# A change to a kernel

A Trainium2 kernel in Tile for eight cores. Each change is traced through the code before it is run; then its result is given, and at the end why.

## The inputs

From the reference program:

~~~python
kernel_name = 'mk_vit_tower_d1_tok_img1024_r4_5ddfb6'
~~~

The reference program's inputs, by name, type and shape, before any split over the cores:

~~~text
x: bfloat16 [128, 3, 224, 224]
L0_tok_W: bfloat16 [256, 768]
L0_tok_b: bfloat16 [256]
L0_attn_w_lqkv: bfloat16 [128, 384]
L0_attn_b_lqkv: bfloat16 [384]
L0_attn_w_gqkv: bfloat16 [128, 384]
L0_attn_b_gqkv: bfloat16 [384]
L0_attn_w_comp: bfloat16 [1024, 256]
L0_attn_b_comp: bfloat16 [256]
L0_attn_w_lproj: bfloat16 [128, 128]
L0_attn_b_lproj: bfloat16 [128]
L0_attn_w_gproj: bfloat16 [128, 128]
L0_attn_b_gproj: bfloat16 [128]
L0_attn_w_gate: bfloat16 [256, 2]
L0_attn_b_gate: bfloat16 [2]
L0_ffn_w_gate: bfloat16 [1024, 256]
L0_ffn_w_up: bfloat16 [1024, 256]
L0_ffn_w_down: bfloat16 [256, 1024]
~~~

## The kernel

This version passes the check below.

~~~python
import numpy as np
import ml_dtypes
import concourse.bass as bass
from concourse import mybir
from concourse.libnrt import (
    PhysicalAddress,
    get_dma_mask_from_physical,
    logical_to_physical_core_id,
)
F32 = mybir.dt.float32
BF16 = mybir.dt.bfloat16
FP16 = mybir.dt.float16
ACT = mybir.ActivationFunctionType
OP = mybir.AluOpType
AX = mybir.AxisListType.X
NIMG = 16
NTOK = 3136
NT = 25
BIG = -1.0e30
MAGIC = 1536.0
EPS_LN = 1e-5
def input_shard_spec():
    return {"x": (("core_a", "core_b", "hbm"), None, None, None)}
BOUNDS = {"l": (0, 32, 64, 96, 128, 160, 192, 193, 194, 195, 196), "g": (0, 25, 49, 74, 98, 123, 147, 172, 196)}
SELW = 240
SPLIT = {"l": (96, 128), "g": (98, 98)}
def _consts():
    n = np.arange(196)
    q, k = n[:, None], n[None, :]
    sel = np.zeros((128, SELW), np.float32)
    for g in range(4):
        for i in range(32):
            sel[32 * g + i, 104 + i] = 1.0
    bparts, boff = [sel], SELW
    kl = np.zeros((128, 128), np.float32)
    for g in range(4):
        for r in range(11):
            kl[r, 32 * g + 16 + r] = 1.0
    vm = np.ones((128, 4), np.float32)
    vm[0:60, 1] = 0.0
    hparts = [np.eye(128, dtype=np.float32), kl, vm]
    info = {}
    for name in ("l", "g"):
        bounds = BOUNDS[name]
        nblk = len(bounds) - 1
        blk = np.searchsorted(np.array(bounds), n, side="right") - 1
        qr = np.zeros((128, 196), np.float32)
        for i in range(nblk):
            qr[1 + i] = blk == i
        qr[32] = 1.0
        if name == "l":
            M = k > q
            BM = blk[None, :] > blk[:, None]
        else:
            img = n // 49
            diff = img[None, :] != img[:, None]
            M = diff | (k > q)
            BM = diff | (blk[None, :] > blk[:, None])
        kr = np.zeros((128, 196), np.float32)
        kr[0] = 1.0
        for i in range(nblk):
            kr[1 + i] = np.where(BM[bounds[i]], -30000.0, 0.0)
        hparts += [qr, kr]
        R = M & ~BM
        strips = []
        for swap in range(2):
            lst = []
            cut = bounds.index(SPLIT[name][swap])
            for rng in (range(0, cut), range(cut, nblk)):
                ent = []
                for b in rng:
                    lo, hi = bounds[b], bounds[b + 1]
                    if hi - lo == 1:
                        continue
                    blkm = R[lo:hi, lo:hi]
                    assert R[lo:hi].sum() == blkm.sum()
                    a = np.zeros((32, hi - lo), np.float32)
                    a[:hi - lo] = np.where(blkm.T if swap else blkm, BIG, 0.0)
                    bparts.append(np.tile(np.concatenate([a, a], axis=1), (4, 1)))
                    ent.append((lo, hi, boff))
                    boff += 2 * (hi - lo)
                lst.append(ent)
            strips.append(lst)
        info[name] = strips
    cb = np.concatenate(bparts, axis=1).astype(ml_dtypes.bfloat16)
    ch = np.concatenate(hparts, axis=1).astype(np.float16)
    return cb, ch, info
def kernel(tc, ins, outs):
    from contextlib import ExitStack
    with ExitStack() as es:
        _body(tc, ins, outs, es)
def _body(tc, ins, outs, es):
    from contextlib import ExitStack
    nc = tc.nc
    x = ins["x"]
    out = outs[0][:, :, :].rearrange("b n c -> (b n) c")
    V, S, G, P = nc.vector, nc.scalar, nc.gpsimd, nc.tensor
    pid = nc.sync.partition_id()
    cb, ch, minfo = _consts()
    cbd = nc.inline_tensor(cb, name="kconstb")
    chd = nc.inline_tensor(ch, name="kconsth")
    const = es.enter_context(tc.tile_pool(name="const", bufs=1))
    work = es.enter_context(tc.tile_pool(name="work", bufs=2))
    small = es.enter_context(tc.tile_pool(name="small", bufs=4))
    sc = es.enter_context(tc.tile_pool(name="sc", bufs=3, space=bass.MemoryType.PSUM))
    mm = es.enter_context(tc.tile_pool(name="mm", bufs=2, space=bass.MemoryType.PSUM))
    def mmt(dt=F32, n=512):
        return mm.tile([128, n], dt, name="mmt", tag="mm")
    def sct():
        return sc.tile([128, 2, 512], F32, name="sct", tag="sc")
    ctb = const.tile([128, cb.shape[1]], BF16, name="ctb")
    cth = const.tile([128, ch.shape[1]], FP16, name="cth")
    wraw = const.tile([128, 2, 768], BF16, name="wraw")
    nc.sync.dma_start(out=wraw[:], in_=ins["L0_tok_W"][:, :].rearrange("(n p) d -> p n d", p=128))
    nc.sync.dma_start(out=cth[:], in_=chd[:, :])
    sel = ctb[:, 0:SELW]
    ident16 = cth[:, 0:128]
    kl = cth[:, 128:256]
    qrow = {"l": cth[:, 260:456], "g": cth[:, 652:848]}
    krow = {"l": cth[:, 456:652], "g": cth[:, 848:1044]}
    vmask = const.tile([128, 2], F32, name="vmask")
    V.tensor_copy(out=vmask[:], in_=cth[:, 256:258])
    identb = const.tile([128, 128], BF16, name="identb")
    V.tensor_copy(out=identb[:], in_=ident16)
    ones = const.tile([128, 128], BF16, name="ones")
    V.memset(ones[:], 1.0)
    ones16 = const.tile([128, 128], FP16, name="ones16")
    V.memset(ones16[:], 1.0)
    onesf = const.tile([128, 128], F32, name="onesf")
    V.memset(onesf[:], 1.0)
    mhalf = const.tile([128, 4], F32, name="mhalf")
    V.memset(mhalf[:], -0.5)
    h = const.tile([128, NT, 256], F32, name="h")
    xT = const.tile([128, 2, NTOK], FP16, name="xT")
    OT = const.tile([128, NTOK], FP16, name="OT")
    OgT = const.tile([128, NTOK], FP16, name="OgT")
    segs = [(4 * k, min(4 * k + 4, NT)) for k in range(7)]
    SEGROWS = 20
    xes = ExitStack()
    xpool = xes.enter_context(tc.tile_pool(name="xpool", bufs=1))
    wtok = xpool.tile([128, 16, 256], BF16, name="wtok")
    NXB = 3
    xbufs = [xpool.tile([128, SEGROWS * 224], BF16, name=f"xs{k}") for k in range(NXB)]
    btok = small.tile([128, 2], BF16, name="btok")
    nc.sync.dma_start(out=btok[:], in_=ins["L0_tok_b"][:].rearrange("(n p) -> p n", p=128))
    def fill(k, p0, eng):
        t = xbufs[k]
        if eng is G:
            G.memset(t[p0:p0 + 32, :], 1.0)
        else:
            V.memset(t[p0:p0 + 32, :], 0.0)
            V.memset(t[p0:p0 + 32, :].rearrange("p (t j) -> p t j", j=16)[:, :, 0:1], 1.0)
    fill(0, 32, V)
    fill(0, 96, G)
    stg = xpool.tile([128, 8, 2, 2, 64], BF16, name="stg")
    G.memset(stg[:, :, :, :, 48:64], 0.0)
    def load_seg(s):
        t0, t1 = segs[s]
        xs = xbufs[s % NXB]
        base = []
        for half in range(2):
            a0, a1 = t0 + 2 * half, min(t0 + 2 * half + 2, t1)
            if a0 >= a1:
                continue
            r0, r1 = 128 * a0 // 14, -(-min(128 * a1, NTOK) // 14)
            base.append(14 * r0)
            r = r0
            while r < r1:
                b, nh = divmod(r, 14)
                e = min(r1, (b + 1) * 14)
                n = e - r
                for c in range(3):
                    src = x[b, c, :, :].rearrange("(nh i) w -> i nh w", i=16)[:, nh:nh + n, :]
                    d0 = (r - r0) * 224
                    p0 = 64 * half + 16 * c
                    nc.sync.dma_start(out=xs[p0:p0 + 16, d0:d0 + n * 224].rearrange("p (r w) -> p r w", w=224), in_=src)
                r = e
        return xs, base
    loads = {0: load_seg(0)}
    nc.sync.dma_start(out=ctb[:], in_=cbd[:, :])
    def prep_tok():
        for hf in range(2):
            for dup in range(2):
                for n in range(2):
                    src = wraw[:, n, :].rearrange("p (c j) -> p j c", j=16)[:, 8 * hf:8 * hf + 8, :]
                    V.tensor_copy(out=stg[:, :, n, dup, 0:48], in_=src)
            for dup in range(2):
                if hf == 0:
                    V.tensor_copy(out=stg[:, 0, :, dup, 48], in_=btok[:])
                else:
                    V.memset(stg[:, 0, :, dup, 48:49], 0.0)
            for j4 in range(2 * hf, 2 * hf + 2):
                ps = mmt(BF16, 1024)
                for jj in range(4):
                    for n in range(2):
                        P.transpose(ps[:, jj * 256 + n * 128:jj * 256 + n * 128 + 128], stg[:, 4 * (j4 % 2) + jj, n, :, :].rearrange("p s c -> p (s c)"), identb[:])
                psv = ps[:, :].rearrange("p (j o) -> p j o", j=4)
                S.copy(out=wtok[0:64, 4 * j4:4 * j4 + 4, :], in_=psv[0:64])
                V.tensor_copy(out=wtok[64:128, 4 * j4:4 * j4 + 4, :], in_=psv[64:128])
        fill(1, 32, V)
        fill(1, 96, G)
        fill(2, 32, V)
        fill(2, 96, G)
    def rstd_of(mv, nb, np_):
        rs = small.tile([128, 4], F32, name="rs")
        ve = small.tile([128, 4], F32, name="ve")
        G.tensor_scalar_add(ve[:np_, :nb], mv[:np_, :nb, 1], EPS_LN)
        G.tensor_tensor(out=rs[:np_, :nb], in0=ve[:np_, :nb], in1=mhalf[:np_, :nb], op=OP.pow)
        ng = small.tile([128, 4], F32, name="ng")
        G.tensor_scalar_mul(ng[:np_, :nb], mv[:np_, :nb, 0], -1.0)
        nm = small.tile([128, 4], F32, name="nm")
        G.tensor_tensor(out=nm[:np_, :nb], in0=ng[:np_, :nb], in1=rs[:np_, :nb], op=OP.mult)
        return rs, nm
    def tokw(i):
        return min(128, NTOK - 128 * i)
    seg_done = [False] * 7
    def seg_job(s):
        t0, t1 = segs[s]
        xs, base = loads[s]
        mv = small.tile([128, 4, 2], F32, name="mv1")
        ps = sct()
        nb = t1 - t0
        for q in range(min(2, nb)):
            for j in range(16):
                for half in range(2):
                    i = t0 + 2 * half + q
                    if i >= t1:
                        continue
                    w = tokw(i)
                    kk = 64
                    off = 16 * (128 * i - base[half])
                    p0 = 64 * half
                    lhs = xs[p0:p0 + kk, off:off + 16 * w].rearrange("p (t j) -> p t j", j=16)[:, :, j]
                    P.matmul(ps[:w, half, q * 256:(q + 1) * 256], lhs, wtok[p0:p0 + kk, j, :], start=(j == 0), stop=(j == 15))
                if j % 4 == 3 and j < 15:
                    yield
            if q == 0:
                yield
        yield
        if s + NXB < 7:
            loads[s + NXB] = load_seg(s + NXB)
        w0 = tokw(t0)
        for i in range(t0, t1):
            q, half = (i - t0) % 2, (i - t0) // 2
            st = small.tile([128, 6], F32, name="st")
            V.bn_stats(out=st[:w0, :], in_=ps[:w0, half, q * 256:(q + 1) * 256])
            V.bn_aggr(out=mv[:w0, i - t0, :], in_=st[:w0, :])
        if nb == 4:
            S.copy(out=h[:, t0:t1, :].rearrange("p (a q) c -> p a (q c)", a=2), in_=ps[:])
        else:
            S.copy(out=h[:w0, t0, :], in_=ps[:w0, 0, 0:256])
        rs, nm = rstd_of(mv, nb, w0)
        xns = []
        for i in range(t0, t1):
            w = tokw(i)
            xn = work.tile([128, 256], FP16, name="xn1", bufs=8)
            G.tensor_scalar(out=xn[:w, :], in0=h[:w, i, :], scalar1=rs[:w, i - t0:i - t0 + 1], scalar2=nm[:w, i - t0:i - t0 + 1], op0=OP.mult, op1=OP.add)
            xns.append(xn)
        for _ in range(8):
            yield
        pst = mmt(FP16, 1024)
        psv = pst[:].rearrange("p (c k) -> p c k", c=2)
        tot = 0
        for i in range(t0, t1):
            w = tokw(i)
            xn = xns[i - t0]
            for c in range(2):
                P.transpose(psv[:, c, tot:tot + w], xn[:w, c * 128:(c + 1) * 128], ident16[:w, :w])
            tot += w
        S.copy(out=xT[:, :, 128 * t0:128 * t0 + tot], in_=psv[:, :, :tot])
        seg_done[s] = True
        yield
    prep_tok()
    for s in range(1, NXB):
        loads[s] = load_seg(s)
    def attn_weights(wname, bname, tag):
        raw = const.tile([128, 384], BF16, name="raw" + tag)
        nc.sync.dma_start(out=raw[:], in_=ins[wname][:, :])
        wq = const.tile([128, 256], BF16, name="wq" + tag)
        wk = const.tile([128, 256], BF16, name="wk" + tag)
        V.memset(wq[:], 0.0)
        V.memset(wk[:], 0.0)
        v8 = lambda t: t.rearrange("p (h d) -> p h d", d=16)
        p8 = lambda t: t.rearrange("p (h d) -> p h d", d=32)[:, :, 0:16]
        V.tensor_scalar_mul(p8(wq[:]), v8(raw[:, 0:128]), 0.25)
        V.tensor_copy(out=p8(wk[:]), in_=v8(raw[:, 128:256]))
        br = const.tile([1, 384], BF16, name="br" + tag)
        nc.sync.dma_start(out=br[:], in_=ins[bname][:].unsqueeze(0))
        row = const.tile([1, 256], BF16, name="brow" + tag)
        V.memset(row[:], 0.0)
        V.tensor_scalar_mul(p8(row[:]), v8(br[:, 0:128]), 0.25)
        ps = mmt()
        P.matmul(ps[:, 0:1], br[:, 256:384], ones[0:1, 0:1], start=True, stop=True)
        bias = const.tile([128, 1], F32, name="bias" + tag)
        V.tensor_copy(out=bias[:], in_=ps[:, 0:1])
        klq = const.tile([128, 2, 128], FP16, name="klq" + tag)
        for t in range(2):
            V.tensor_copy(out=klq[:, t, :], in_=kl)
            V.tensor_copy(out=klq[32:33, t, :], in_=row[:, t * 128:(t + 1) * 128])
        return dict(wq=wq, wk=wk, wv=raw[:, 256:384], bv=bias[:, 0:1], klq=klq, qr=qrow[tag], kr=krow[tag], strips=minfo[tag])
    wl = attn_weights("L0_attn_w_lqkv", "L0_attn_b_lqkv", "l")
    wg_ = attn_weights("L0_attn_w_gqkv", "L0_attn_b_gqkv", "g")
    wcomp = const.tile([128, 8, 128], BF16, name="wcomp")
    nc.sync.dma_start(out=wcomp[:], in_=ins["L0_attn_w_comp"][:, 128:256].rearrange("(n p) c -> p n c", p=128))
    bcr = const.tile([1, 128], BF16, name="bcr")
    nc.sync.dma_start(out=bcr[:], in_=ins["L0_attn_b_comp"][128:256].unsqueeze(0))
    ps = mmt()
    P.matmul(ps[:, 0:1], bcr[:], ones[0:1, 0:1], start=True, stop=True)
    bcomp = const.tile([128, 1], F32, name="bcomp")
    V.tensor_copy(out=bcomp[:], in_=ps[:, 0:1])
    wgb = const.tile([128, 256, 2], BF16, name="wgb")
    nc.sync.dma_start(out=wgb[:], in_=ins["L0_attn_w_gate"][:, :].unsqueeze(0).to_broadcast([128, 256, 2]))
    wgd = const.tile([128, 256], F32, name="wgd")
    V.tensor_sub(out=wgd[:], in0=wgb[:, :, 0], in1=wgb[:, :, 1])
    bgb = const.tile([128, 2], BF16, name="bgb")
    nc.sync.dma_start(out=bgb[:], in_=ins["L0_attn_b_gate"][:].unsqueeze(0).to_broadcast([128, 2]))
    hbg = const.tile([128, 1], F32, name="hbg")
    V.tensor_sub(out=hbg[:], in0=bgb[:, 0:1], in1=bgb[:, 1:2])
    V.tensor_scalar_mul(hbg[:], hbg[:], 0.5)
    bm = const.tile([128, 257], FP16, name="bm")
    V.memset(bm[:], 0.0)
    brow = const.tile([1, 257], F32, name="browp")
    dlc = const.tile([1, 2], F32, name="dlc")
    def proj_weights(k, wname, bname, tag):
        wst = work.tile([128, 128], BF16, name="wst", bufs=1)
        nc.sync.dma_start(out=wst[:], in_=ins[wname][:, :])
        wp = const.tile([128, 129], FP16, name="wp" + tag)
        o0, fc = (1, 0) if k else (0, 128)
        wd = wgd[:, k * 128:(k + 1) * 128]
        V.tensor_copy(out=wp[:, o0:o0 + 128], in_=wst[:])
        tmp = work.tile([128, 128], F32, name="foldtmp")
        V.tensor_tensor(out=tmp[:], in0=wst[:], in1=wd, op=OP.mult)
        fs = small.tile([128, 1], F32, name="fs")
        V.tensor_reduce(out=fs[:], in_=tmp[:], axis=AX, op=OP.add)
        V.tensor_copy(out=wp[:, fc:fc + 1], in_=fs[:])
        bp = const.tile([1, 128], BF16, name="bp" + tag)
        nc.sync.dma_start(out=bp[:], in_=ins[bname][:].unsqueeze(0))
        V.tensor_copy(out=brow[:, k * 128:k * 128 + 128], in_=bp[:])
        tmp2 = work.tile([1, 128], F32, name="foldtmp2")
        V.tensor_tensor(out=tmp2[:], in0=bp[:], in1=wd[0:1, :], op=OP.mult)
        V.tensor_reduce(out=dlc[:, k:k + 1], in_=tmp2[:], axis=AX, op=OP.add)
        return wp
    wpl = proj_weights(0, "L0_attn_w_lproj", "L0_attn_b_lproj", "l")
    wpg = proj_weights(1, "L0_attn_w_gproj", "L0_attn_b_gproj", "g")
    V.tensor_tensor(out=brow[:, 256:257], in0=dlc[:, 0:1], in1=dlc[:, 1:2], op=OP.add)
    V.tensor_copy(out=bm[0:1, :], in_=brow[:])
    V.tensor_tensor(out=bm[32:33, :], in0=brow[:], in1=bm[0:1, :], op=OP.subtract)
    warmrow = const.tile([128, 512], BF16, name="warmrow")
    G.memset(warmrow[:], 0.0)
    TILE0 = (0, 68)
    vaugs = {"l": [], "g": []}
    pts_ = {"l": [], "g": []}
    mscs = []
    for kind, nbuf in (("l", 5), ("g", 2)):
        for b in range(nbuf):
            va = const.tile([128, 2, 8, 17], FP16, name=f"vaug{kind}{b}")
            G.memset(va[:], 1.0)
            if kind == "l":
                V.tensor_scalar_mul(va[:, 1, :, 16], va[:, 1, :, 16], vmask[:, 1:2])
            vaugs[kind].append(va)
    for kind, nbuf in (("l", 2), ("g", 1)):
        for b in range(nbuf):
            p0 = const.tile([128, 4, 2, 196], FP16, name=f"pt0{kind}{b}")
            p1 = const.tile([128, 4, 2, 128], FP16, name=f"pt1{kind}{b}")
            G.memset(p0[:], 1.0)
            G.memset(p1[:], 0.0 if kind == "l" else 1.0)
            pts_[kind].append((p0, p1))
    for b in range(3):
        mc = const.tile([128, 2, 2, 4, 32], FP16, name=f"msc{b}")
        G.memset(mc[:], 0.0)
        mscs.append(mc)
    pending = []
    def score_tile(lhs, rhs, r0, c0, ncol, strips, hp, post):
        sps = sct()
        mms = []
        first = True
        for lo, hi, off in strips:
            for gi in range(2):
                r = slice(32 * (2 * hp + gi), 32 * (2 * hp + gi) + 32)
                view = sps[:, gi, 0:2 * ncol].rearrange("p (t k) -> p t k", t=2)
                msk = ctb[r, off:off + 2 * (hi - lo)].rearrange("p (t k) -> p t k", t=2)
                mms.append((view[:, :, lo - c0:hi - c0], sel[r, 104 - (lo - r0):104 - (lo - r0) + 128], msk, first, False))
            first = False
        for t in range(2):
            for gi in range(2):
                r = slice(32 * (2 * hp + gi), 32 * (2 * hp + gi) + 32)
                mms.append((sps[:, gi, t * ncol:(t + 1) * ncol], lhs[r, t, r0:r0 + 128], rhs[r, t, c0:c0 + ncol], False, t == 1))
        pending.append((mms, lambda: post(sps)))
    def flush():
        k = 0
        while any(k < len(m) for m, _ in pending):
            for m, _ in pending:
                for o, l, r, st, sp in m[k:k + 2]:
                    P.matmul(o, l, r, start=st, stop=sp, skip_group_check=True)
            k += 2
        for _, post in pending:
            post()
        pending.clear()
    unit_done = {}
    def warm(ps, n):
        if n:
            P.matmul(ps[:, 0:n], identb[:], warmrow[:, 0:n], start=True, stop=True, skip_group_check=True)
    def unit_job(idx, key, src, w, OTd):
        glob = key[0] == "g"
        kd = key[0]
        kn_ = sum(u[0] == kd for u in units[:idx])
        va, msc = vaugs[kd][kn_ % len(vaugs[kd])], mscs[idx % 3]
        ptb = pts_[kd][kn_ % len(pts_[kd])]
        if glob:
            src = src()
        qps = mmt()
        warm(qps, 512)
        for t in range(2):
            P.matmul(qps[:, t * 196:(t + 1) * 196], w["wq"][:, t * 128:(t + 1) * 128], src, start=True, stop=False)
            P.matmul(qps[:, t * 196:(t + 1) * 196], w["klq"][:, t, :], w["qr"], start=False, stop=True)
        q0 = work.tile([128, 2, 196], FP16, name="q0", bufs=4)
        S.copy(out=q0[:], in_=qps[:, 0:392].rearrange("p (t n) -> p t n", t=2))
        kps = mmt()
        for t in range(2):
            P.matmul(kps[:, t * 196:(t + 1) * 196], w["wk"][:, t * 128:(t + 1) * 128], src, start=True, stop=False)
            P.matmul(kps[:, t * 196:(t + 1) * 196], kl, w["kr"], start=False, stop=True)
        kT = work.tile([128, 2, 196], FP16, name="kT", bufs=5)
        S.copy(out=kT[:], in_=kps[:, 0:392].rearrange("p (t n) -> p t n", t=2))
        yield
        yield
        vps = mmt()
        for ki in range(2):
            P.matmul(vps[:, ki * 128:(ki + 1) * 128], src[:, TILE0[ki]:TILE0[ki] + 128], w["wv"], start=True, stop=True)
        vv = vps[:, 0:256].rearrange("p (k h d) -> p k h d", k=2, d=16)
        if glob:
            S.copy(out=va[:, :, :, 0:16], in_=vv)
        else:
            S.copy(out=va[:, 0, :, 0:16], in_=vv[:, 0])
            S.activation(out=va[:, 1, :, 0:16], in_=vv[:, 1], func=ACT.Copy, scale=vmask[:, 1:2])
        yield
        yield
        sq, split = SPLIT[kd]
        for qi in range(2):
            ko, kn = (98 * qi, 98) if glob else (0, (sq, 196)[qi])
            for hp in range(2):
                hs = 1 - hp
                def rowmax(sps, qi=qi, hs=hs, kn=kn):
                    V.tensor_reduce(
                        out=msc[:, qi, :, 2 * hs:2 * hs + 2, 16].rearrange("p t g -> p g t"),
                        in_=sps[:, :, 0:2 * kn].rearrange("p g (t k) -> p g t k", t=2),
                        axis=AX, op=OP.max, negate=True)
                score_tile(q0, kT, TILE0[qi], ko, kn, w["strips"][0][qi], hs, rowmax)
                yield
        yield
        yield
        mps = mmt()
        warm(mps, 512)
        P.matmul(mps[:, 0:392], ident16, q0[:].rearrange("p t n -> p (t n)"), start=True, stop=False, skip_group_check=True)
        for qi in range(2):
            for t in range(2):
                m0, m1 = ((0, sq), (sq, 196))[qi]
                P.matmul(mps[:, t * 196 + m0:t * 196 + m1], msc[:, qi, t, :, :].rearrange("p g d -> p (g d)"), ident16[:, m0 - TILE0[qi]:m1 - TILE0[qi]], start=False, stop=True, skip_group_check=True)
        qa = work.tile([128, 2, 196], FP16, name="qa", bufs=3)
        S.copy(out=qa[:], in_=mps[:, 0:392].rearrange("p (t n) -> p t n", t=2))
        yield
        yield
        for ki in range(2):
            qo, qn, po = ((0, split if glob else 196, 0), (split, 196 - split, split - 68))[ki]
            for hp in range(2):
                def expo(sps, ki=ki, hp=hp, po=po, qn=qn):
                    S.activation(out=ptb[ki][:, 2 * hp:2 * hp + 2, :, po:po + qn], in_=sps[:, :, 0:2 * qn].rearrange("p g (t k) -> p g t k", t=2), func=ACT.Exp)
                score_tile(kT, qa, TILE0[ki], qo, qn, w["strips"][1][ki], hp, expo)
                yield
        yield
        pv = mmt()
        first = True
        for qi in range(2):
            for ki in range(qi + 1):
                if glob and ki != qi:
                    continue
                p0 = TILE0[qi] if ki == 0 else 0
                for hd in range(8):
                    t, g = hd // 4, hd % 4
                    P.matmul(pv[:, qi * 136 + hd * 17:qi * 136 + hd * 17 + 17], ptb[ki][:, g, t, p0:p0 + 128], va[:, ki, hd, :], start=first, stop=True, skip_group_check=True)
                    first = False
        on = work.tile([128, 16, 16], FP16, name="on")
        rc = small.tile([128, 16], F32, name="rc")
        pvv = pv[:, 0:272].rearrange("p (h d) -> p h d", d=17)
        V.reciprocal(out=rc[:], in_=pvv[:, :, 16])
        V.tensor_tensor(out=on[:], in0=pvv[:, :, 0:16], in1=rc[:].unsqueeze(2).to_broadcast([128, 16, 16]), op=OP.mult)
        yield
        yield
        ops = mmt()
        for qi in range(2):
            a0, a1 = ((0, split), (split - 68, 128))[qi]
            P.matmul(ops[:, TILE0[qi] + a0:TILE0[qi] + a1], on[:, 8 * qi:8 * qi + 8, :].rearrange("p h d -> p (h d)"), ident16[:, a0:a1], start=True, stop=True)
        if not glob:
            S.activation(out=OTd, in_=ops[:, 0:196], func=ACT.Identity, bias=w["bv"])
        else:
            S.activation(out=OTd.rearrange("p (k r) -> p k r", r=4), in_=ops[:, 0:196].unsqueeze(2).to_broadcast([128, 196, 4]), func=ACT.Identity, bias=w["bv"])
        for _ in range(2):
            yield
        unit_done[key] = True
        yield
    sw = const.tile([128, 3], F32, name="sw")
    scl = const.tile([128, NT, 2], F32, name="scl")
    wgT = const.tile([128, 2, 1024], BF16, name="wgT")
    wuT = const.tile([128, 2, 1024], BF16, name="wuT")
    wdT = const.tile([128, 8, 256], BF16, name="wdT")
    fspec = [("L0_ffn_w_gate", 256, 1024, wgT), ("L0_ffn_w_up", 256, 1024, wuT), ("L0_ffn_w_down", 1024, 256, wdT)]
    fraws = []
    def ffn_loads():
        for name, kin, kout, dst in fspec[len(fraws):len(fraws) + 2]:
            nr = kout // 128
            raw = work.tile([128, 2048], BF16, name="fraw", bufs=2)
            nc.sync.dma_start(out=raw[:].rearrange("p (n f) -> p n f", n=nr), in_=ins[name][:, :].rearrange("(n p) f -> p n f", p=128))
            fraws.append(raw)
    def ffn_weight_job():
        for k, (name, kin, kout, dst) in enumerate(fspec):
            nr = kout // 128
            nf = kin // 128
            raw = fraws[k]
            asum = small.tile([128, 2], F32, name="asum")
            for hf in range(2):
                V.tensor_reduce(out=asum[:, hf:hf + 1], in_=raw[:, hf * 1024:(hf + 1) * 1024], axis=AX, op=OP.add, apply_absolute_value=True)
                yield
            ps = mmt()
            P.matmul(ps[:, 0:2], onesf[:], asum[:], start=True, stop=True)
            tot = small.tile([128, 1], F32, name="atot")
            V.tensor_reduce(out=tot[:], in_=ps[:, 0:2], axis=AX, op=OP.add)
            V.tensor_scalar(out=sw[:, k:k + 1], in0=tot[:], scalar1=1.0 / (kin * kout), scalar2=1e-5, op0=OP.mult, op1=OP.max)
            inv = small.tile([128, 1], F32, name="winv")
            V.reciprocal(out=inv[:], in_=sw[:, k:k + 1])
            V.tensor_scalar_mul(sw[:, k:k + 1], sw[:, k:k + 1], 1.0 / 127.0)
            q = work.tile([128, 2048], FP16, name="fq", bufs=1)
            V.tensor_scalar(out=q[:], in0=raw[:], scalar1=inv[:], scalar2=MAGIC, op0=OP.mult, op1=OP.add)
            yield
            V.tensor_scalar(out=q[:], in0=q[:], scalar1=MAGIC + 1.0, scalar2=MAGIC - 1.0, op0=OP.min, op1=OP.max)
            yield
            if k == 0:
                ffn_loads()
            qv = q[:].rearrange("p (n f) -> p n f", n=nr)
            nn = min(8, nr)
            fw = 8 // nn
            for f0 in range(0, nf, fw):
                pt = mmt(FP16, 1024)
                for ff in range(fw):
                    for n in range(nn):
                        P.transpose(pt[:, (ff * nn + n) * 128:(ff * nn + n + 1) * 128], qv[:, n, (f0 + ff) * 128:(f0 + ff + 1) * 128], ident16)
                    if ff % 2 == 1 or nn == 8:
                        yield
                S.activation(out=dst[:, f0:f0 + fw, :], in_=pt[:, :].rearrange("p (f o) -> p f o", f=fw), func=ACT.Copy, bias=-MAGIC)
                yield
    xes2 = {}
    def late_pool():
        if not xes2:
            xes.close()
            late = es.enter_context(tc.tile_pool(name="late", bufs=2, reuse_waits="tile"))
            xes2["late"] = late
            xes2["osb"] = late.tile([128, NT, 256], BF16, name="osb", bufs=1)
        return xes2["late"]
    xqT = const.tile([128, 2, NTOK], BF16, name="xqT")
    batches = [list(range(4 * k, min(4 * k + 4, NT))) for k in range(7)]
    proj_done = set()
    def project_job(bi):
        batch = batches[bi]
        nb = len(batch)
        i0 = batch[0]
        w = tokw(i0)
        pg = mmt()
        pp = sct()
        for i in batch:
            k = i - i0
            tl = slice(128 * i, 128 * i + w)
            P.matmul(pg[:w, k:k + 1], ones16[:, :w], bm[:, 256:257], start=(k == 0), stop=False, skip_group_check=True)
            P.matmul(pg[:w, k:k + 1], OT[:, tl], wpl[:, 128:129], start=False, stop=False, skip_group_check=True)
            P.matmul(pg[:w, k:k + 1], OgT[:, tl], wpg[:, 0:1], start=False, stop=True, skip_group_check=True)
        for i in batch:
            k = i - i0
            tl = slice(128 * i, 128 * i + w)
            o = pp[:w, k // 2, (k % 2) * 256:(k % 2) * 256 + 256]
            P.matmul(o, ones16[:, :w], bm[:, 0:256], start=(k % 2 == 0), stop=False, skip_group_check=True)
            P.matmul(o[:, 0:128], OT[:, tl], wpl[:, 0:128], start=False, stop=False, skip_group_check=True)
            P.matmul(o[:, 128:256], OgT[:, tl], wpg[:, 1:129], start=False, stop=True, skip_group_check=True)
        yield
        th = small.tile([128, 4], F32, name="th")
        S.activation(out=th[:w, :nb], in_=pg[:w, 0:nb], func=ACT.Tanh, scale=0.5, bias=hbg[:w, :])
        g = small.tile([128, 4, 2], F32, name="gates")
        V.tensor_scalar(out=g[:w, :nb, 0], in0=th[:w, :nb], scalar1=0.5, scalar2=0.5, op0=OP.mult, op1=OP.add)
        V.tensor_scalar(out=g[:w, :nb, 1], in0=th[:w, :nb], scalar1=-0.5, scalar2=0.5, op0=OP.mult, op1=OP.add)
        gp = work.tile([128, 4, 2, 128], F32, name="gp", bufs=2)
        V.tensor_tensor(out=gp[:w, :nb, :, :], in0=pp[:w, :, :].rearrange("p a (b c d) -> p (a b) c d", b=2, c=2)[:, :nb], in1=g[:w, :nb, :].unsqueeze(3).to_broadcast([w, nb, 2, 128]), op=OP.mult)
        for k in range(nb):
            G.tensor_tensor(out=h[:w, i0 + k, :], in0=h[:w, i0 + k, :], in1=gp[:w, k, :, :].rearrange("p c d -> p (c d)"), op=OP.add)
        yield
        yield
        yield
        yield
        mv = small.tile([128, 4, 2], F32, name="mv2")
        for i in batch:
            st = small.tile([128, 6], F32, name="st")
            V.bn_stats(out=st[:w, :], in_=h[:w, i, :])
            V.bn_aggr(out=mv[:w, i - i0, :], in_=st[:w, :])
            yield
        rs, nm = rstd_of(mv, nb, w)
        xn = work.tile([128, 4, 256], F32, name="xn2", bufs=1)
        for i in batch:
            k = i - i0
            G.tensor_scalar(out=xn[:w, k, :], in0=h[:w, i, :], scalar1=rs[:w, k:k + 1], scalar2=nm[:w, k:k + 1], op0=OP.mult, op1=OP.add)
            yield
        yield
        mx = small.tile([128, 4], F32, name="mx")
        for k in range(nb):
            V.tensor_reduce(out=mx[:w, k:k + 1], in_=xn[:w, k, :], axis=AX, op=OP.max, apply_absolute_value=True)
        V.tensor_scalar_max(mx[:w, :nb], mx[:w, :nb], 1e-5)
        V.tensor_scalar_mul(scl[:w, i0:i0 + nb, 0], mx[:w, :nb], sw[:w, 0:1])
        V.tensor_scalar_mul(scl[:w, i0:i0 + nb, 1], mx[:w, :nb], sw[:w, 1:2])
        ra = small.tile([128, 4], F32, name="ra")
        V.reciprocal(out=ra[:w, :nb], in_=mx[:w, :nb])
        V.tensor_scalar_mul(ra[:w, :nb], ra[:w, :nb], 127.0)
        yield
        xqs = []
        for i in batch:
            k = i - i0
            xq = work.tile([128, 256], FP16, name="xq", bufs=8)
            G.tensor_scalar(out=xq[:w, :], in0=xn[:w, k, :], scalar1=ra[:w, k:k + 1], scalar2=MAGIC, op0=OP.mult, op1=OP.add)
            xqs.append(xq)
            yield
        yield
        yield
        ps = mmt(FP16, 1024)
        psv = ps[:].rearrange("p (c k) -> p c k", c=2)
        for k in range(nb):
            for c in range(2):
                P.transpose(psv[:, c, k * 128:k * 128 + w], xqs[k][:w, c * 128:(c + 1) * 128], ident16[:w, :w])
        tot = 128 * (nb - 1) + w
        S.activation(out=xqT[:, :, 128 * i0:128 * i0 + tot], in_=psv[:, :, :tot], func=ACT.Copy, bias=-MAGIC)
        proj_done.add(bi)
        yield
    cTs = {}
    def comp_job(gI):
        cps = mmt()
        n = 0
        for r in range(4):
            for c in range(2):
                rhs = xT[:, c, 784 * gI:784 * gI + 784].rearrange("p (t r) -> p t r", r=4)[:, :, r]
                P.matmul(cps[:, 0:196], wcomp[:, 2 * r + c, :], rhs, start=(n == 0), stop=(n == 7))
                n += 1
            if r == 1:
                yield
        cT = work.tile([128, 196], FP16, name="cT")
        S.activation(out=cT[:], in_=cps[:, 0:196], func=ACT.Identity, bias=bcomp[:])
        cTs[gI] = cT
        yield
    units = []
    for gI, at in enumerate((2, 1, 0, 0)):
        grp = [("l", b) for b in range(max(2, 4 * gI), 4 * gI + 4)]
        units += grp[:at] + [("g", gI)] + grp[at:]
    units += [("l", 0), ("l", 1)]
    porder = [1, 2, 3, 4, 5, 6, 0]
    forder = [1, 2, 3, 4, 5, 0, 6]
    def tokens_ready(n):
        return all(seg_done[s] for s in range(7) if 512 * s < n)
    ffn_loads()
    jobs = [seg_job(0)]
    wjob = False
    nseg, nunit, nproj = 1, 0, 0
    USTART = 0
    slot = 0
    last_seg, last_unit, last_proj = 0, -4, -99
    ms = tc.manual_schedule(engines={mybir.EngineType.DVE, mybir.EngineType.PE})
    ms.__enter__()
    first_region = True
    while True:
        if nseg < 7 and slot - last_seg >= 8:
            jobs.append(seg_job(nseg))
            nseg += 1
            last_seg = slot
        if first_region and nseg >= 7 and all(seg_done):
            ms.__exit__(None, None, None)
            ms = tc.manual_schedule(engines={mybir.EngineType.DVE})
            ms.__enter__()
            first_region = False
        if nseg >= 5 and not wjob:
            jobs.append(ffn_weight_job())
            wjob = True
        if nunit < len(units) and slot - last_unit >= 4 and slot >= USTART:
            kind, k = units[nunit]
            need = 196 * (k + 1) if kind == "l" else 784 * (k + 1)
            if tokens_ready(need):
                if kind == "l":
                    jobs.append(unit_job(nunit, units[nunit], xT[:, 0, 196 * k:196 * k + 196], wl, OT[:, 196 * k:196 * k + 196]))
                    nxt = units[nunit + 1] if nunit + 1 < len(units) else ("l", 0)
                    if nxt[0] == "g" and tokens_ready(784 * (nxt[1] + 1)):
                        jobs.append(comp_job(nxt[1]))
                else:
                    if k not in cTs:
                        for _ in comp_job(k):
                            pass
                    jobs.append(unit_job(nunit, units[nunit], (lambda k=k: cTs[k][:]), wg_, OgT[:, 784 * k:784 * k + 784]))
                nunit += 1
                last_unit = slot
        if nproj < 7 and slot - last_proj >= 10:
            bi = porder[nproj]
            a, n = 512 * bi, min(512 * (bi + 1), NTOK)
            if all(("l", b) in unit_done for b in range(16) if 196 * b < n and 196 * (b + 1) > a) and all(("g", gI) in unit_done for gI in range(4) if 784 * gI < n and 784 * (gI + 1) > a):
                jobs.append(project_job(bi))
                nproj += 1
                last_proj = slot
        for j in list(jobs):
            try:
                next(j)
            except StopIteration:
                jobs.remove(j)
        flush()
        slot += 1
        assert slot < 2000
        if nunit == len(units) and slot >= last_unit + 16:
            break
    ms.__exit__(None, None, None)
    late = late_pool()
    osb = xes2["osb"]
    gath = nc.dram_tensor("gath", [8, NTOK, 256], BF16)
    def ffn_job(i):
        w = tokw(i)
        gu = late.tile([128, 1024], BF16, name="gu")
        for half in range(2):
            ps = sct()
            for k in range(2):
                lhs = xqT[:, k, 128 * i:128 * i + w]
                P.matmul(ps[:w, 0, :], lhs, wgT[:, k, half * 512:(half + 1) * 512], start=(k == 0), stop=(k == 1))
                P.matmul(ps[:w, 1, :], lhs, wuT[:, k, half * 512:(half + 1) * 512], start=(k == 0), stop=(k == 1))
            gt = late.tile([128, 512], BF16, name="gt")
            S.activation(out=gt[:w, :], in_=ps[:w, 0, :], func=ACT.Silu, scale=scl[:w, i, 0:1])
            V.scalar_tensor_tensor(out=gu[:w, half * 512:(half + 1) * 512], in0=ps[:w, 1, :], scalar=scl[:w, i, 1:2], in1=gt[:w, :], op0=OP.mult, op1=OP.mult)
            yield
        m = small.tile([128, 1], F32, name="m2")
        V.tensor_reduce(out=m[:w, :], in_=gu[:w, :], axis=AX, op=OP.max, apply_absolute_value=True)
        V.tensor_scalar_max(m[:w, :], m[:w, :], 1e-5)
        r = small.tile([128, 1], F32, name="r2")
        V.reciprocal(out=r[:w, :], in_=m[:w, :])
        V.tensor_scalar_mul(r[:w, :], r[:w, :], 127.0)
        sd = small.tile([128, 1], F32, name="sd")
        V.tensor_scalar_mul(sd[:w, :], m[:w, :], sw[:w, 2:3])
        q = late.tile([128, 1024], FP16, name="q2")
        G.tensor_scalar(out=q[:w, :], in0=gu[:w, :], scalar1=r[:w, :], scalar2=MAGIC, op0=OP.mult, op1=OP.add)
        yield
        yield
        tp = mmt(FP16, 1024)
        tpv = tp[:].rearrange("p (k n) -> p k n", k=8)
        for k in range(8):
            P.transpose(tpv[:, k, :w], q[:w, k * 128:(k + 1) * 128], ident16[:w, :w])
        qT = late.tile([128, 8, 128], BF16, name="qT")
        S.activation(out=qT[:, :, :w], in_=tpv[:, :, :w], func=ACT.Copy, bias=-MAGIC)
        yield
        dps = mmt()
        for k in range(8):
            P.matmul(dps[:w, 0:256], qT[:, k, :w], wdT[:, k, :], start=(k == 0), stop=(k == 7))
        V.scalar_tensor_tensor(out=osb[:w, i, :], in0=dps[:w, 0:256], scalar=sd[:w, :], in1=h[:w, i, :], op0=OP.mult, op1=OP.add)
        ffn_done.add(i)
        yield
    ffn_done = set()
    gview = gath[:, :, :]
    with tc.collective(replica_groups=[list(range(8))], shared_outs=[gview], sems=7) as cc:
        def send(fi, bi):
            batch = batches[bi]
            i0, nb = batch[0], len(batch)
            k0 = 128 * i0
            n = 128 * (nb - 1) + tokw(batch[-1])
            pp = min(n, 128)
            srcb = osb[:pp, i0:i0 + nb, :]
            nc.sync.dma_start(out=out[k0:k0 + n, :].rearrange("(t p) f -> p t f", p=pp), in_=srcb)
            for arm in tc.SwitchCoreId([mybir.EngineType.Pool], n=128):
                rank = arm.logical % 8
                me = logical_to_physical_core_id(arm.logical, arm.node_id_4, trn_type="TRN2")
                tgt = logical_to_physical_core_id(arm.logical - rank, arm.node_id_4, trn_type="TRN2")
                if rank == 0:
                    if fi == 0:
                        cc.wait_entry_barrier(synchronizes=[gview])
                    tot = 0
                    for r in range(1, 8):
                        pr = logical_to_physical_core_id(arm.logical + r, arm.node_id_4, trn_type="TRN2")
                        tot += bin(get_dma_mask_from_physical(pr, me)).count("1")
                    cc.wait_inc(cc.sems[bi], tot, acquire=[gview[:, k0:k0 + n, :]])
                else:
                    pa = PhysicalAddress.from_phys(tgt)
                    cc.remote_dma(
                        gview[rank, k0:k0 + n, :].rearrange("(t p) f -> p t f", p=pp), srcb,
                        remote_sem=cc.sems[bi], pid=pa.pnc, routing_id=pa.rid,
                        dma_engine_mask=get_dma_mask_from_physical(me, tgt))
            ov = out.rearrange("(r k) f -> r k f", r=8)
            with tc.If(pid == 0):
                nc.sync.dma_start(out=ov[1:8, k0:k0 + n, :], in_=gview[1:8, k0:k0 + n, :])
        tiles = [(fi, bi, i) for fi, bi in enumerate(forder) for i in batches[bi]]
        nffn = nsent = 0
        last_ffn = -9
        while True:
            if nproj < 7 and slot - last_proj >= 10:
                bi = porder[nproj]
                a, n = 512 * bi, min(512 * (bi + 1), NTOK)
                if all(("l", b) in unit_done for b in range(16) if 196 * b < n and 196 * (b + 1) > a):
                    jobs.append(project_job(bi))
                    nproj += 1
                    last_proj = slot
            if nffn < len(tiles) and slot - last_ffn >= 3 and tiles[nffn][1] in proj_done:
                jobs.append(ffn_job(tiles[nffn][2]))
                nffn += 1
                last_ffn = slot
            for j in list(jobs):
                try:
                    next(j)
                except StopIteration:
                    jobs.remove(j)
            flush()
            while nsent < len(forder) and all(i in ffn_done for i in batches[forder[nsent]]):
                send(nsent, forder[nsent])
                nsent += 1
            slot += 1
            assert slot < 2000
            if nsent == len(forder):
                break
~~~

## The check

Each version is built for the chip and then run in the instruction-level simulator with its race detector on. The run must end, and the outputs must be finite and agree with the reference within bounds. A version can fail by a data race, a semaphore race, a deadlock, NaN or inf, wrong values, a read of memory that it has not written, or a refusal by the build. The simulator fills memory that was never written with NaN and refuses most reads of bytes that still belong to an earlier tile. Tile gives a tile its slot at its first write; tiles of one tag take their slots in the order in which the code first writes them, while other ready work may be reordered; a deadlock over slots is found when the kernel is built.

## Change 1, to the kernel above

~~~diff
--- before.py
+++ after.py
@@ -387,15 +387,16 @@
                 mms.append((sps[:, gi, t * ncol:(t + 1) * ncol], lhs[r, t, r0:r0 + 128], rhs[r, t, c0:c0 + ncol], False, t == 1))
         pending.append((mms, lambda: post(sps)))
     def flush():
-        k = 0
-        while any(k < len(m) for m, _ in pending):
-            for m, _ in pending:
-                for o, l, r, st, sp in m[k:k + 2]:
-                    P.matmul(o, l, r, start=st, stop=sp, skip_group_check=True)
-            k += 2
-        for _, post in pending:
-            post()
+        for a in range(0, len(pending), 2):
+            two = pending[a:a + 2]
+            for k in range(0, max(len(m) for m, _ in two), 2):
+                for m, _ in two:
+                    for o, l, r, st, sp in m[k:k + 2]:
+                        P.matmul(o, l, r, start=st, stop=sp, skip_group_check=True)
+            for _, post in two:
+                post()
         pending.clear()
+    held = [False]
     unit_done = {}
     def warm(ps, n):
         if n:
@@ -526,7 +527,6 @@
             V.tensor_scalar(out=sw[:, k:k + 1], in0=tot[:], scalar1=1.0 / (kin * kout), scalar2=1e-5, op0=OP.mult, op1=OP.max)
             inv = small.tile([128, 1], F32, name="winv")
             V.reciprocal(out=inv[:], in_=sw[:, k:k + 1])
-            V.tensor_scalar_mul(sw[:, k:k + 1], sw[:, k:k + 1], 1.0 / 127.0)
             q = work.tile([128, 2048], FP16, name="fq", bufs=1)
             V.tensor_scalar(out=q[:], in0=raw[:], scalar1=inv[:], scalar2=MAGIC, op0=OP.mult, op1=OP.add)
             yield
@@ -562,6 +562,9 @@
         nb = len(batch)
         i0 = batch[0]
         w = tokw(i0)
+        while held[0]:
+            yield
+        held[0] = True
         pg = mmt()
         pp = sct()
         for i in batch:
@@ -585,6 +588,7 @@
         V.tensor_scalar(out=g[:w, :nb, 1], in0=th[:w, :nb], scalar1=-0.5, scalar2=0.5, op0=OP.mult, op1=OP.add)
         gp = work.tile([128, 4, 2, 128], F32, name="gp", bufs=2)
         V.tensor_tensor(out=gp[:w, :nb, :, :], in0=pp[:w, :, :].rearrange("p a (b c d) -> p (a b) c d", b=2, c=2)[:, :nb], in1=g[:w, :nb, :].unsqueeze(3).to_broadcast([w, nb, 2, 128]), op=OP.mult)
+        held[0] = False
         for k in range(nb):
             G.tensor_tensor(out=h[:w, i0 + k, :], in0=h[:w, i0 + k, :], in1=gp[:w, k, :, :].rearrange("p c d -> p (c d)"), op=OP.add)
         yield
@@ -607,12 +611,11 @@
         mx = small.tile([128, 4], F32, name="mx")
         for k in range(nb):
             V.tensor_reduce(out=mx[:w, k:k + 1], in_=xn[:w, k, :], axis=AX, op=OP.max, apply_absolute_value=True)
-        V.tensor_scalar_max(mx[:w, :nb], mx[:w, :nb], 1e-5)
+        V.tensor_scalar(out=mx[:w, :nb], in0=mx[:w, :nb], scalar1=1e-5, scalar2=1.0 / 127.0, op0=OP.max, op1=OP.mult)
         V.tensor_scalar_mul(scl[:w, i0:i0 + nb, 0], mx[:w, :nb], sw[:w, 0:1])
         V.tensor_scalar_mul(scl[:w, i0:i0 + nb, 1], mx[:w, :nb], sw[:w, 1:2])
         ra = small.tile([128, 4], F32, name="ra")
         V.reciprocal(out=ra[:w, :nb], in_=mx[:w, :nb])
-        V.tensor_scalar_mul(ra[:w, :nb], ra[:w, :nb], 127.0)
         yield
         xqs = []
         for i in batch:
@@ -632,6 +635,55 @@
         S.activation(out=xqT[:, :, 128 * i0:128 * i0 + tot], in_=psv[:, :, :tot], func=ACT.Copy, bias=-MAGIC)
         proj_done.add(bi)
         yield
+    ffn_done = set()
+    def ffn_job(i):
+        w = tokw(i)
+        late, osb = xes2["late"], xes2["osb"]
+        gu = late.tile([128, 1024], BF16, name="gu")
+        for half in range(2):
+            while held[0]:
+                yield
+            held[0] = True
+            ps = sct()
+            for k in range(2):
+                lhs = xqT[:, k, 128 * i:128 * i + w]
+                P.matmul(ps[:w, 0, :], lhs, wgT[:, k, half * 512:(half + 1) * 512], start=(k == 0), stop=(k == 1))
+                P.matmul(ps[:w, 1, :], lhs, wuT[:, k, half * 512:(half + 1) * 512], start=(k == 0), stop=(k == 1))
+            gt = late.tile([128, 512], BF16, name="gt")
+            S.activation(out=gt[:w, :], in_=ps[:w, 0, :], func=ACT.Silu, scale=scl[:w, i, 0:1])
+            if busy[0]:
+                yield
+            V.scalar_tensor_tensor(out=gu[:w, half * 512:(half + 1) * 512], in0=ps[:w, 1, :], scalar=scl[:w, i, 1:2], in1=gt[:w, :], op0=OP.mult, op1=OP.mult)
+            held[0] = False
+            if not busy[0]:
+                yield
+        m = small.tile([128, 1], F32, name="m2")
+        V.tensor_reduce(out=m[:w, :], in_=gu[:w, :], axis=AX, op=OP.max, apply_absolute_value=True)
+        V.tensor_scalar(out=m[:w, :], in0=m[:w, :], scalar1=1e-5, scalar2=1.0 / 127.0, op0=OP.max, op1=OP.mult)
+        r = small.tile([128, 1], F32, name="r2")
+        V.reciprocal(out=r[:w, :], in_=m[:w, :])
+        sd = small.tile([128, 1], F32, name="sd")
+        V.tensor_scalar_mul(sd[:w, :], m[:w, :], sw[:w, 2:3])
+        q = late.tile([128, 1024], FP16, name="q2")
+        G.tensor_scalar(out=q[:w, :], in0=gu[:w, :], scalar1=r[:w, :], scalar2=MAGIC, op0=OP.mult, op1=OP.add)
+        yield
+        yield
+        tp = mmt(FP16, 1024)
+        tpv = tp[:].rearrange("p (k n) -> p k n", k=8)
+        for k in range(8):
+            P.transpose(tpv[:, k, :w], q[:w, k * 128:(k + 1) * 128], ident16[:w, :w])
+        qT = late.tile([128, 8, 128], BF16, name="qT")
+        S.activation(out=qT[:, :, :w], in_=tpv[:, :, :w], func=ACT.Copy, bias=-MAGIC)
+        yield
+        dps = mmt()
+        for k in range(8):
+            P.matmul(dps[:w, 0:256], qT[:, k, :w], wdT[:, k, :], start=(k == 0), stop=(k == 7))
+        if busy[0]:
+            yield
+        V.scalar_tensor_tensor(out=osb[:w, i, :], in0=dps[:w, 0:256], scalar=sd[:w, :], in1=h[:w, i, :], op0=OP.mult, op1=OP.add)
+        ffn_done.add(i)
+        yield
+    busy = [True]
     cTs = {}
     def comp_job(gI):
         cps = mmt()
@@ -648,12 +700,12 @@
         cTs[gI] = cT
         yield
     units = []
-    for gI, at in enumerate((2, 1, 0, 0)):
-        grp = [("l", b) for b in range(max(2, 4 * gI), 4 * gI + 4)]
+    for gI, at in enumerate((3, 1, 0, 0)):
+        grp = [("l", b) for b in range(4 * gI, 4 * gI + 4)]
         units += grp[:at] + [("g", gI)] + grp[at:]
-    units += [("l", 0), ("l", 1)]
-    porder = [1, 2, 3, 4, 5, 6, 0]
-    forder = [1, 2, 3, 4, 5, 0, 6]
+    porder = list(range(7))
+    forder = list(range(7))
+    tiles = [(bi, i) for bi in forder for i in batches[bi]]
     def tokens_ready(n):
         return all(seg_done[s] for s in range(7) if 512 * s < n)
     ffn_loads()
@@ -661,6 +713,8 @@
     wjob = False
     nseg, nunit, nproj = 1, 0, 0
     USTART = 0
+    FGAP = 6
+    nffn, last_ffn = 0, -9
     slot = 0
     last_seg, last_unit, last_proj = 0, -4, -99
     ms = tc.manual_schedule(engines={mybir.EngineType.DVE, mybir.EngineType.PE})
@@ -676,6 +730,7 @@
             ms = tc.manual_schedule(engines={mybir.EngineType.DVE})
             ms.__enter__()
             first_region = False
+            late_pool()
         if nseg >= 5 and not wjob:
             jobs.append(ffn_weight_job())
             wjob = True
@@ -695,13 +750,17 @@
                     jobs.append(unit_job(nunit, units[nunit], (lambda k=k: cTs[k][:]), wg_, OgT[:, 784 * k:784 * k + 784]))
                 nunit += 1
                 last_unit = slot
-        if nproj < 7 and slot - last_proj >= 10:
+        if not first_region and nproj < 7 and slot - last_proj >= 10:
             bi = porder[nproj]
             a, n = 512 * bi, min(512 * (bi + 1), NTOK)
             if all(("l", b) in unit_done for b in range(16) if 196 * b < n and 196 * (b + 1) > a) and all(("g", gI) in unit_done for gI in range(4) if 784 * gI < n and 784 * (gI + 1) > a):
                 jobs.append(project_job(bi))
                 nproj += 1
                 last_proj = slot
+        if not first_region and nffn < len(tiles) and slot - last_ffn >= FGAP and tiles[nffn][0] in proj_done:
+            jobs.append(ffn_job(tiles[nffn][1]))
+            nffn += 1
+            last_ffn = slot
         for j in list(jobs):
             try:
                 next(j)
@@ -713,48 +772,9 @@
         if nunit == len(units) and slot >= last_unit + 16:
             break
     ms.__exit__(None, None, None)
-    late = late_pool()
+    busy[0] = False
     osb = xes2["osb"]
     gath = nc.dram_tensor("gath", [8, NTOK, 256], BF16)
-    def ffn_job(i):
-        w = tokw(i)
-        gu = late.tile([128, 1024], BF16, name="gu")
-        for half in range(2):
-            ps = sct()
-            for k in range(2):
-                lhs = xqT[:, k, 128 * i:128 * i + w]
-                P.matmul(ps[:w, 0, :], lhs, wgT[:, k, half * 512:(half + 1) * 512], start=(k == 0), stop=(k == 1))
-                P.matmul(ps[:w, 1, :], lhs, wuT[:, k, half * 512:(half + 1) * 512], start=(k == 0), stop=(k == 1))
-            gt = late.tile([128, 512], BF16, name="gt")
-            S.activation(out=gt[:w, :], in_=ps[:w, 0, :], func=ACT.Silu, scale=scl[:w, i, 0:1])
-            V.scalar_tensor_tensor(out=gu[:w, half * 512:(half + 1) * 512], in0=ps[:w, 1, :], scalar=scl[:w, i, 1:2], in1=gt[:w, :], op0=OP.mult, op1=OP.mult)
-            yield
-        m = small.tile([128, 1], F32, name="m2")
-        V.tensor_reduce(out=m[:w, :], in_=gu[:w, :], axis=AX, op=OP.max, apply_absolute_value=True)
-        V.tensor_scalar_max(m[:w, :], m[:w, :], 1e-5)
-        r = small.tile([128, 1], F32, name="r2")
-        V.reciprocal(out=r[:w, :], in_=m[:w, :])
-        V.tensor_scalar_mul(r[:w, :], r[:w, :], 127.0)
-        sd = small.tile([128, 1], F32, name="sd")
-        V.tensor_scalar_mul(sd[:w, :], m[:w, :], sw[:w, 2:3])
-        q = late.tile([128, 1024], FP16, name="q2")
-        G.tensor_scalar(out=q[:w, :], in0=gu[:w, :], scalar1=r[:w, :], scalar2=MAGIC, op0=OP.mult, op1=OP.add)
-        yield
-        yield
-        tp = mmt(FP16, 1024)
-        tpv = tp[:].rearrange("p (k n) -> p k n", k=8)
-        for k in range(8):
-            P.transpose(tpv[:, k, :w], q[:w, k * 128:(k + 1) * 128], ident16[:w, :w])
-        qT = late.tile([128, 8, 128], BF16, name="qT")
-        S.activation(out=qT[:, :, :w], in_=tpv[:, :, :w], func=ACT.Copy, bias=-MAGIC)
-        yield
-        dps = mmt()
-        for k in range(8):
-            P.matmul(dps[:w, 0:256], qT[:, k, :w], wdT[:, k, :], start=(k == 0), stop=(k == 7))
-        V.scalar_tensor_tensor(out=osb[:w, i, :], in0=dps[:w, 0:256], scalar=sd[:w, :], in1=h[:w, i, :], op0=OP.mult, op1=OP.add)
-        ffn_done.add(i)
-        yield
-    ffn_done = set()
     gview = gath[:, :, :]
     with tc.collective(replica_groups=[list(range(8))], shared_outs=[gview], sems=7) as cc:
         def send(fi, bi):
@@ -786,19 +806,17 @@
             ov = out.rearrange("(r k) f -> r k f", r=8)
             with tc.If(pid == 0):
                 nc.sync.dma_start(out=ov[1:8, k0:k0 + n, :], in_=gview[1:8, k0:k0 + n, :])
-        tiles = [(fi, bi, i) for fi, bi in enumerate(forder) for i in batches[bi]]
-        nffn = nsent = 0
-        last_ffn = -9
+        nsent = 0
         while True:
-            if nproj < 7 and slot - last_proj >= 10:
+            if not first_region and nproj < 7 and slot - last_proj >= 10:
                 bi = porder[nproj]
                 a, n = 512 * bi, min(512 * (bi + 1), NTOK)
                 if all(("l", b) in unit_done for b in range(16) if 196 * b < n and 196 * (b + 1) > a):
                     jobs.append(project_job(bi))
                     nproj += 1
                     last_proj = slot
-            if nffn < len(tiles) and slot - last_ffn >= 3 and tiles[nffn][1] in proj_done:
-                jobs.append(ffn_job(tiles[nffn][2]))
+            if nffn < len(tiles) and slot - last_ffn >= 3 and tiles[nffn][0] in proj_done:
+                jobs.append(ffn_job(tiles[nffn][1]))
                 nffn += 1
                 last_ffn = slot
             for j in list(jobs):
~~~

### Trace

1. Inventory, in diff order.
   - `flush` emits pending score tiles two at a time (tag "sc", 3 slots of 2 banks).
   - `held` is new.
   - `sw` loses its 1/127 factor.
   - `project_job` takes `held` around `pg` and `pp`.
   - `mx` gains 1/127, and `ra` loses its 127.
   - `ffn_job` moves above the loop. It gains `held`, `busy` and extra yields, and `m` gains 1/127.
   - `units`, `porder`, `forder` and `tiles` are reordered.
   - `late_pool()` runs when the first region ends.
   - Projection starts only after that region, and FFN tiles now start inside the main loop.
   - The old `ffn_job` is gone, and the collective loop keeps running counters.

2. Scales. Before, `scl = mx*(sw/127)` and `ra = 127/mx`. Now `mx' = max(mx,1e-5)/127`, so `scl = mx'*sw` and `ra = 1/mx' = 127/mx`. The down path has `m' = m/127`, `sd = m'*sw[2]` and `r = 1/m'`. All three uses of `sw` (columns 0, 1, 2) receive the factor exactly once. `inv` reads `sw` before the deleted line, so it does not change. The two-op `tensor_scalar` has immediates and fp32 SBUF operands, which is legal. Values agree up to rounding.

3. How many score tiles can be pending in a slot? A unit scores in calls 4–7 and 12–15. Starts are at least 4 slots apart, so each window holds at most one unit. The maximum is 2, hence one pair per flush, interleaved as before. Each tile has its own two banks, and its first mask matmul has `start=True` per bank. No accumulation group is disturbed.

4. Can the three "sc" slots lock up while DVE keeps program order? `project_job` holds `pp` across one yield until the `gp` multiply. `ffn_job` with `busy` holds `ps` across one yield until `scalar_tensor_tensor`. Both sit between `held[0] = True` and `held[0] = False`, so one held tile plus two score tiles make three. When `ffn_job` clears `held` and takes it again for half 1 in one call, the first `ps` has its last reader already emitted. The `rowmax` before that reader needs only the other two slots. In the first region `seg_job` holds one, but projection and FFN are barred by `not first_region`, which turns true only after `all(seg_done)`. The room suffices.

5. Can `while held[0]` spin for ever? A new project behind an FFN job sees it held at t and t+1 and free at t+2. FFN jobs start 6 apart and hold for two slots. If the region ends while a job holds it, the resumed job still runs its `held[0] = False`. No starvation.

6. The "mm" slots (two) are the harder case. `dps` now stays across a yield until a DVE instruction. `pg` may stay too, as may a half-written `cps`. Suppose `dps` and `pg` fill both slots and a unit's `pv` is due before the STT in DVE order. `pg` waits only for the tanh on ACT, which is not under the manual order and needs only a `th` slot (4, freed by earlier reads). Then `pv` takes that slot. `cps` in the second region needs four more matmuls on PE, also not manual there, over `xT` written long before. Two `dps` at once would need one FFN job to lose 6 slots to the next; step 5 bounds the delay at about 2.

7. In the first region PE is manual too, so half-written tiles matter. Segment k starts at slot 8k and is done at 8k+16 (the last, shorter, at 61). Units run: l0 17, l1 21, l2 25 (with `comp_job(0)`), g0 29, l3 33, l4 37, g1 41 (comp inline), l5 45, l6 49, l7 53 (with `comp_job(2)`), g2 57. `ffn_weight_job` starts at slot 32. Its third matrix leaves `pt` half written across 52→53 and 55→56. `cps` is half written across 25→26 and 53→54. At 53 the weight job stands earlier in `jobs` and finishes its transposes before `cps` begins, so only an ACT read remains for `pt`. The two half-writes never overlap.

8. Are weights written before the earlier FFN reads? The weight job takes calls 0–25, slots 32–57. `sw[:, 2:3]` is written about slot 50. The first projection cannot start before 62, and the first FFN tile waits for `proj_done`. `xqT` and `scl` are written by that projection before `proj_done.add(bi)`.

9. Reordered units. Batch 0 needs l0, l1, l2 and g0, tested by the main loop's condition. The collective loop omits the g test, but g3 starts at least 16 slots before l15 and the loop breaks 16 slots after l15 starts, so `OgT` is complete. Rotation: l `ptb` pairs repeat at least 8 slots later (exp at call 12, so 20, after `pv` at 17). The single g pair repeats at least 12 later. Five l `vaug` tiles give 22 against 17. `msc` gives 16 against 10. None is overwritten before its read.

10. `xn2` has one slot. With unequal `held` delays two projections may run 8 apart, so B's first write precedes A's last `xq` read in code. Both are Pool work, which is not manual, and A's `xq` needs only A's own `ra` from call 14. B's write waits, A's read proceeds, and DVE needs B's `xn` only five calls later. A delay, not a cycle.

11. `late_pool()` closes `xpool` once every `seg_done` is true. `wtok`, `xbufs` and `stg` have no later user. Late tags total 27136 bytes (12800+4096+2048+4096+4096) against xpool's 39168 (8192+26880+4096). `reuse_waits="tile"` orders the reuse. No new tag is added, so space does not grow. How the builder treats a pool opened inside `manual_schedule` is not printed.

12. Names and sends. `xes2["late"]`, `held`, `ffn_done` and `busy` exist before any `ffn_job` runs. `tiles[nffn]` is now `(bi, i)`, with indices 0 and 1 used in both loops. `send` still gets `nsent` 0 first, so the entry wait remains. `sems[bi]` covers each batch once, and `osb` is rebound before `send`. ACT reads bank 0 of `ps` while DVE reads bank 1, and the Trainium skill's PSUM page makes collisions a matter of the same bank, so the pair is safe.

13. Weighing. Nothing traced ends in a fault. The riskiest new access is `dps` kept across a yield beside `pg` in a two-slot tag; the ACT-only reader of `pg` closes it, and `held` closes the "sc" side. A slot deadlock is the remaining worry, with the mid-loop pool second. The forecast is a pass.

Verdict before the run: it passes the check (chance of passing: 80 in 100).

### Result

The version passed the check.

## Why change 1 passed

A near version deadlocked:

~~~text
concourse.bass_interp.DeadlockException: Deadlock detected!
Tile sct_2221 (needed by I-2259, InstMatmult from kernel.py::394) is waiting for a slot of tag 'sc' of pool 'sc' (bufs=3); all of that tag's slots are held by sct_2069, sct_2211, sct_2232.
If the tiles on a line above must be live at the same time, raise bufs= for their tag or give some of them another tag.
Core 0, ins I-2260, InstMatmult from kernel.py::394 deadlocked waiting for instruction I-2259, InstMatmult from kernel.py::394 to start in instruction I-2260
Core 0, ins I-2261, InstMatmult from kernel.py::394 deadlocked waiting for instruction I-2260, InstMatmult from kernel.py::394 to start in instruction I-2261
[cut]
~~~

From that version to this one (the hunks that bear on the fault; one other is left out):

~~~diff
--- before.py
+++ after.py
@@ -388,13 +388,14 @@
         pending.append((mms, lambda: post(sps)))
     def flush():
-        k = 0
-        while any(k < len(m) for m, _ in pending):
-            for m, _ in pending:
-                for o, l, r, st, sp in m[k:k + 2]:
-                    P.matmul(o, l, r, start=st, stop=sp, skip_group_check=True)
-            k += 2
-        for _, post in pending:
-            post()
+        for a in range(0, len(pending), 2):
+            two = pending[a:a + 2]
+            for k in range(0, max(len(m) for m, _ in two), 2):
+                for m, _ in two:
+                    for o, l, r, st, sp in m[k:k + 2]:
+                        P.matmul(o, l, r, start=st, stop=sp, skip_group_check=True)
+            for _, post in two:
+                post()
         pending.clear()
+    held = [False]
     unit_done = {}
     def warm(ps, n):
@@ -562,4 +563,7 @@
         i0 = batch[0]
         w = tokw(i0)
+        while held[0]:
+            yield
+        held[0] = True
         pg = mmt()
         pp = sct()
@@ -585,4 +589,5 @@
         gp = work.tile([128, 4, 2, 128], F32, name="gp", bufs=2)
         V.tensor_tensor(out=gp[:w, :nb, :, :], in0=pp[:w, :, :].rearrange("p a (b c d) -> p (a b) c d", b=2, c=2)[:, :nb], in1=g[:w, :nb, :].unsqueeze(3).to_broadcast([w, nb, 2, 128]), op=OP.mult)
+        held[0] = False
         for k in range(nb):
             G.tensor_tensor(out=h[:w, i0 + k, :], in0=h[:w, i0 + k, :], in1=gp[:w, k, :, :].rearrange("p c d -> p (c d)"), op=OP.add)
@@ -637,4 +642,7 @@
         gu = late.tile([128, 1024], BF16, name="gu")
         for half in range(2):
+            while held[0]:
+                yield
+            held[0] = True
             ps = sct()
             for k in range(2):
@@ -647,4 +655,5 @@
                 yield
             V.scalar_tensor_tensor(out=gu[:w, half * 512:(half + 1) * 512], in0=ps[:w, 1, :], scalar=scl[:w, i, 1:2], in1=gt[:w, :], op0=OP.mult, op1=OP.mult)
+            held[0] = False
             if not busy[0]:
                 yield
@@ -742,5 +751,5 @@
                 nunit += 1
                 last_unit = slot
-        if nproj < 7 and slot - last_proj >= 10:
+        if not first_region and nproj < 7 and slot - last_proj >= 10:
             bi = porder[nproj]
             a, n = 512 * bi, min(512 * (bi + 1), NTOK)
~~~

The easiest place to break is tag `sc`, with three slots and DVE order fixed, also PE order in the first region. Replaying the near version's loop gives the owners of the named tiles. `seg_job(6)` starts at slot 48 and keeps `ps` until `bn_stats` at 53. g0 starts at 29 and sets `unit_done` at 50, so `project_job(0)` starts at 51 and keeps `pp` until the `gp` multiply at 52. In the same flush, l4's second score window and l5's first (both 49–52) each need a tile. That is four live tiles. At slot 51 l4 and l5 stand before `project_job(0)` in `jobs`, so l4's score tile is made first, then l5's, then `pp`. That order fits `sct_2211` as l4's tile, `sct_2221` as l5's and `sct_2232` as `pp`, with `sct_2069` the segment's tile. `pp` is created last but is written before `flush` runs, so it has a slot and l5's tile has none. l4's remaining matmuls stand behind l5's first one (I-2259) in the fixed PE order, so `expo` cannot free l4's tile. DVE's `gp` multiply stands behind l5's `rowmax`, whose tile has no slot, and the segment's `bn_stats` stands behind both.

The passing version's `if not first_region and nproj < 7` delays projection to slot 62, after segment 6 finishes at 61. `held` then keeps `pp` and an FFN `ps` from being live together, so one held tile plus two scores fit. That second-region crowding without `held` was not run. `held` alone would not cure slot 51, since `seg_job` never takes it. The paired `flush` changes nothing here, because at most two tiles are pending. The slot limit comes from the code and the message.

The trace in hindsight. Step 4 decided it: "projection and FFN are barred by `not first_region`", plus one held tile and two score tiles making three. Recounts agree: segment 6 done at 61, g0 started at 29, weight job slots 32–57, 27136 bytes against 39168. Step 3's maximum of two pending tiles also holds. The trace did not work out that projection would otherwise start at slot 51 beside segment 6's tile. The bound of about 2 slots in steps 5 and 6 was an estimate, and step 11 left open how the builder treats the pool opened inside `manual_schedule`. The result shows that neither caused a fault in this build and simulator run; it does not measure the bound and says nothing about the chip.

To carry over. When work is moved earlier under a fixed engine order, count per slot every PSUM tile of the tag that stays live across a yield, including those of jobs that do not take the new lock, plus the tiles the flush needs.
